# A change to a kernel

A Trainium2 kernel in raw Bass. Each change is traced through the code before it is run; then its result is given, and at the end why.

## The inputs

From the reference program:

~~~python
kernel_name = 'mk_conv_seq_d2_conv_nchw256_r2_6fe9de'
~~~

The reference program's inputs, by name, type and shape:

~~~text
x: float32 [8, 128, 32, 32]
L0_conv_norm_w: float32 [128]
L0_conv_norm_b: float32 [128]
L0_conv_wq: float32 [128, 128]
L0_conv_bq: float32 [128]
L0_conv_wk: float32 [128, 128]
L0_conv_bk: float32 [128]
L0_conv_wv: float32 [128, 128]
L0_conv_bv: float32 [128]
L0_conv_wp: float32 [128, 128]
L0_conv_bp: float32 [128]
L1_conv_w1: float32 [49, 32]
L1_conv_b1: float32 [32]
L1_conv_w2: float32 [32, 3]
L1_conv_b2: float32 [3]
L1_conv_wr: float32 [128, 128]
~~~

## The kernel

This version passes the check below. Parts that the changes do not touch are left out, as marked.

~~~python
from contextlib import ExitStack
import numpy as np
import concourse.bass as bass
from concourse import mybir
F32 = mybir.dt.float32
F32R = mybir.dt.float32r
ALU = mybir.AluOpType
ACT = mybir.ActivationFunctionType
AX = mybir.AxisListType
B, C, SIDE = 8, 128, 32
N = SIDE * SIDE
P = 128
HALF = 512
TILES = N // P
GROUPS = 16
GN_EPS = 1e-6
SCALE = float(C) ** -0.5
# ... lines 18 to 64 left out
def shape_tables():
# ... lines 66 to 74 left out
    for a in range(-r, r + 1):
# ... lines 76 to 79 left out
        o.append(z.T @ (dft.conj().T @ wrapped @ dft) @ z)
# ... lines 81 to 102 left out
    for c in range(2):
        for hl in range(16):
            for a in range(NZ):
                for q in range(NZ):
                    v = z[16 * c + hl, a]
                    syn[hl * NZ + q, T_PR + c * P + a * NZ + q] = v
                    for half in (0, LO):
                        syn[half + a * NZ + q, T_EX + c * CH + hl * NZ + q] = -v
    for third in (0, K_MID, K_LO):
        syn[third:third + NF, T_COS:T_COS + N] = \
# ... lines 113 to 126 left out
    for i, (a, b) in enumerate(taps):
# ... lines 128 to 137 left out
def attention_filter_kernel(nc, x, norm_w, norm_b, wq, bq, wk, bk, wv, bv, wp, bp, w1, b1, w2, b2,
                            wr, xt, ana, syn, gam, misc, out):
    x_v = x.rearrange("b c h w -> b c (h w)")
    out_v = out.rearrange("b c h w -> c b (h w)")
    with ExitStack() as ctx:
        def sb(name, shape, dt=F32):
            return ctx.enter_context(nc.sbuf_tensor(name, shape, dt))
        def sem(name):
            return ctx.enter_context(nc.semaphore(name))
        X = sb("X", [P, B * N])
        T = sb("T", [P, N])
        XTF = sb("XTF", [P, N])
        HNH, HNL = sb("HNH", [P, N], F32R), sb("HNL", [P, N], F32R)
        QH, QL = sb("QH", [P, N], F32R), sb("QL", [P, N], F32R)
        KH, KL = sb("KH", [P, N], F32R), sb("KL", [P, N], F32R)
        VH, VL = sb("VH", [P, TILES, P], F32R), sb("VL", [P, TILES, P], F32R)
        E = sb("E", [P, 4 * N])
        ETH = sb("ETH", [P, 2 * TILES * HALF], F32R)
        ETL = sb("ETL", [P, 2 * TILES * HALF], F32R)
        XTH, XTL = sb("XTH", [P, TILES, P], F32R), sb("XTL", [P, TILES, P], F32R)
        R = sb("R", [P, B * UR])
        ANH, ANL = sb("ANH", [P, UW], F32R), sb("ANL", [P, UW], F32R)
        MISC = sb("MISC", [P, M_END])
        WRAW = E[:, 0:5 * P].rearrange("p (i c) -> p i c", i=5)
        WT = E[:, 5 * P:9 * P].rearrange("p (i c) -> p i c", i=4)
        WPT = E[:, 9 * P:10 * P]
        WH, WL = sb("WH", [P, 4, P], F32R), sb("WL", [P, 4, P], F32R)
        VEC = sb("VEC", [P, 6])
# ... lines 166 to 171 stand in the diff
        GA, GB = sb("GA", [P, 1]), sb("GB", [P, 1])
        GAO = sb("GAO", [P, 1])
        MINUS_HALF, ONE = sb("MINUS_HALF", [P, 1]), sb("ONE", [P, 1])
        UNUSED = sb("UNUSED", [P, 1])
        NMX, RS, RI = sb("NMX", [P, 2]), sb("RS", [P, 4]), sb("RI", [P, 4])
        W1, B1, W2 = sb("W1", [NK, HID]), sb("B1", [HID, 1]), sb("W2", [HID, 3])
        B2 = sb("B2", [NK, 3])
        C25, W1S, HIDV = sb("C25", [NF, B]), sb("W1S", [NF, HID]), sb("HIDV", [HID, B])
        ML = sb("ML", [NK, ML_END, B])
        FR = R[:, :].rearrange("p (b u) -> p b u", b=B)[:, :, UO + 2 * CH:UO + UA]
        K = sb("K", [NK, B])
        K3 = sb("K3", [K_ROWS, 2 * B], F32R)
        PS = ctx.enter_context(nc.psum_tensor("PS", [P, 8 * HALF], F32))
        eye = MISC[:, M_EYE:M_EYE + P]
        avg = MISC[:, M_AVG:M_AVG + P]
        QI, KI, VI, RI_ = 0, 1, 2, 3
        def s_bank(t):
            return PS[:, (t % 2) * N:(t % 2 + 1) * N]
        def bank(i, n=HALF, parts=P):
            return PS[0:parts, i * HALF:i * HALF + n]
# ... lines 192 to 197 stand in the diff
        def carve(n):
            a = at[0]
            at[0] += n
            return ETH[:, a:a + n], ETL[:, a:a + n]
# ... lines 202 to 205 left out
        VTH, VTL = carve(4 * P)
        GH, GL = carve(4 * CH)
        ZH, ZL = carve(N)
        KB = carve(P)[0]
# ... lines 210 to 215 stand in the diff
        G3S = T[0:NK, 7 * P:8 * P]
        GC = T[0:CH, 5 * P:5 * P + B * 4 * NZ]
# ... lines 218 to 224 stand in the diff
            p_s v_mx a_exp v_ri g_scl p_tr a_hi v_lo
            p_pv v_x1 g_x1 p_xt a_xh v_xl p_u a_ur
            v_m2 a_mag p_c25 v_c25 p_hid v_hid p_par v_ml v_n2 a_nr a_lam v_ex a_ex p_sum v_k
            p_k3 a_k3 v_k3 g_g3z a_gam g_gam p_g v_g a_sh v_syl
# ... lines 229 to 232 left out
        def passes(hi1, lo1, hi2, lo2):
            return ((hi1, hi2), (hi1, lo2), (lo1, hi2))
# ... lines 235 to 249 left out
        def is_later(n):
            return not isinstance(n, int) or n > 0
        @block.sync
        def _(sp):
# ... lines 254 to 256 left out
            sp.wait_ge(s["d_vec"], 16 * 6)
# ... lines 258 to 264 left out
            for b in range(1, B):
                sp.dma_start(X[:, b * N:(b + 1) * N], x_v[b]).then_inc(s["d_xs"], 16)
# ... lines 267 to 277 left out
            with sp.Fori(0, B - 1) as b:
                sp.wait_ge(s["v_o"], 2 * b + 2)
                sp.dma_start(out_v[:, bass.ds(b, 1), :], X[:, bass.ds(b * N, N)])\
                    .then_inc(s["d_out"], 16)
            for h in range(2):
                half = slice(h * HALF, (h + 1) * HALF)
                sp.wait_ge(s["v_o"], 2 * (B - 1) + h + 1)
                sp.dma_start(out_v[:, B - 1, half], X[:, (B - 1) * N + h * HALF:][:, 0:HALF])\
# ... lines 286 to 288 left out
        def _(pe):
            def mm(o, a, b_, start, stop):
                return pe.matmul(o, a, b_, start=start, stop=stop)
            pe.wait_ge(s["d_misc"], 16)
            def group_norm_mean(n, bk_):
                pe.wait_ge(s["v_st"], 3 * n + 3)
                mm(bank(bk_)[:, GN1_AT:GN1_AT + 1], avg, MV[:, 0:1], True, True)\
                    .then_inc(s["p_gn1"], 1)
            def group_norm_variance(n, bk_):
                pe.wait_ge(s["v_gn"], 6 * n + 2)
                mm(bank(bk_)[:, GN2_AT:GN2_AT + 1], avg, GD[:], True, True).then_inc(s["p_gn2"], 1)
            group_norm_mean(0, PV_BANK)
            pe.wait_ge(s["d_w"], 16 * 3)
            pe.wait_ge(s["d_w2"], 16 * 2)
            for slot, i in enumerate((0, 1, 3, 4)):
                ins = pe.transpose(bank(MISC_BANK)[:, slot * P:(slot + 1) * P], WRAW[:, i, :], eye)
            ins.then_inc(s["p_wt"], 1)
            group_norm_variance(0, PV_BANK)
            pe.wait_ge(s["v_wpt"], 1)
            pe.wait_ge(s["v_gn"], 3)
            pe.wait_ge(s["d_vec"], 16 * 6)
            mm(bank(PV_BANK)[:, 0:P], WRAW[:, 2, :], WPT, True, True)
# ... lines 311 to 323 stand in the diff
                                                      HNH[:, h * HALF:(h + 1) * HALF],
# ... lines 325 to 337 stand in the diff
                                 r[:, h * HALF:(h + 1) * HALF], n == 0, n == 2)
                ins.then_inc(s["p_s"], 1)
            def transposes(b, t):
                pe.wait_ge(s["g_scl"], TILES * b + t + 1)
                for k in range(2):
                    if is_later(b) or t > 0:
                        pe.wait_ge(s["v_lo"], 2 * (TILES * b + t) + k - 1)
                    for j in range(4):
                        c0 = (t % 4) * N + (4 * k + j) * P
                        ins = pe.transpose(bank(ET_BANK + k)[:, j * P:(j + 1) * P],
                                           E[:, c0:c0 + P], eye)
                    ins.then_inc(s["p_tr"], 1)
            def values(b, h, c, pv=PV_BANK):
                if c == 0:
                    pe.wait_ge(s["v_lo"], 16 * b + 8 * h + 8)
                    if pv == PV_BANK and (is_later(b) or h > 0):
# ... lines 354 to 358 left out
                for j in (2 * c, 2 * c + 1):
                    e0 = (h * TILES + j) * HALF
                    for n, (a, r) in enumerate(passes(VH[:, j, :], VL[:, j, :],
                                                      ETH[:, e0:e0 + HALF], ETL[:, e0:e0 + HALF])):
                        ins = mm(bank(pv), a, r, j == 0 and n == 0, j == TILES - 1 and n == 2)
# ... lines 364 to 367 left out
            def out_project(p, h, nxt):
                pe.wait_ge(s["v_ol"], 2 * p + h + 1)
                if h == 0:
                    if is_later(p):
                        pe.wait_ge(s["a_ur"], p + 1)
                else:
                    pe.wait_ge(s["v_xl"], 2 * p + 1)
                    if nxt:
                        pe.wait_ge(s["v_gn"], 6 * p + 15)
                d_ = slice(h * HALF, (h + 1) * HALF)
                for n, (a, r) in enumerate(passes(WH[:, VI, :], WL[:, VI, :],
                                                  HNH[:, d_], HNL[:, d_])):
                    ins = mm(bank(MISC_BANK), a, r, n == 0, n == 2)
                ins.then_inc(s["p_op"], 1)
            def x1_transposes(p, h):
                pe.wait_ge(s["v_x1"], 2 * p + h + 1)
                for j in range(4):
                    c0 = h * HALF + j * P
                    ins = pe.transpose(bank(MISC_BANK)[:, j * P:(j + 1) * P], T[:, c0:c0 + P], eye)
                ins.then_inc(s["p_xt"], 1)
            def features(t, o):
                start, width, at = ana_cols(t)
                cols = slice(start, start + width)
                for n, (a, r) in enumerate(passes(XTH[:, t, :], XTL[:, t, :],
# ... lines 392 to 395 left out
            def analysis(p):
                pe.wait_ge(s["v_xl"], 2 * p + 2)
                pe.wait_ge(s["g_al"], 1)
# ... lines 399 to 401 left out
            def rt(n):
                pe.wait_ge(s["g_rst"], 2 * n + 2)
                if is_later(n):
# ... lines 405 to 407 left out
                for i, c in enumerate((1, 2, 3, 0)):
# ... lines 409 to 411 left out
            def r3(n, after_mix=True):
# ... lines 413 to 417 left out
                for c in range(2):
                    w = slice(T_PR + c * P, T_PR + (c + 1) * P)
                    d_ = slice((2 + c) * P, (3 + c) * P)
                    for a, r in passes(SYH[0:CH, w], SYL[0:CH, w], RTH[0:CH, d_], RTL[0:CH, d_]):
                        ins = mm(bank(5)[:, 0:P], a, r, m == 0, m == 5)
                        m += 1
                ins.then_inc(s["p_r3"], 1)
            def v3(n):
                pe.wait_ge(s["a_r3"], n + 1)
                pe.wait_ge(s["v_g3s"], n + 1)
                mm(bank(5)[:, P:2 * P], G3S, R3S, True, True).then_inc(s["p_v3"], 1)
            def vt(n):
                pe.wait_ge(s["v_gl"], n + 1)
                for i in range(4):
                    d_ = slice(i * P, (i + 1) * P)
                    g = slice(i * CH, (i + 1) * CH)
                    jobs = list(passes(GH[0:CH, g], GL[0:CH, g], RTH[0:CH, d_], RTL[0:CH, d_]))
                    if i >= 2:
                        if i == 2:
                            pe.wait_ge(s["v_v3l"], n + 1)
                        w = slice(T_EX + (i - 2) * CH, T_EX + (i - 1) * CH)
                        jobs += [(SYH[:, w], V3), (SYL[0:NK, w], V3[0:NK, :])]
                    for m, (a, r) in enumerate(jobs):
                        ins = mm(bank(6)[0:CH, d_], a, r, m == 0, m == len(jobs) - 1)
                ins.then_inc(s["p_vt"], 1)
            def khat(n, h):
# ... lines 444 to 446 left out
                if is_later(n):
                    pe.wait_ge(s["a_kh2"], 2 * n + h - 1)
                w = slice(T_COS + h * HALF, T_COS + (h + 1) * HALF)
                mm(bank(2 + h), KB[0:K_ROWS, :], SYH[0:K_ROWS, w], True, True)\
                    .then_inc(s["p_kh"], 1)
            def z(b, h):
                pe.wait_ge(s["v_vtl"], b + 1)
                jobs = []
                d_ = slice((2 + h) * P, (3 + h) * P)
                for a, r in passes(VTH[0:CH, d_], VTL[0:CH, d_], SYH[0:CH, T_U2:T_U2 + HALF],
                                   SYL[0:CH, T_U2:T_U2 + HALF]):
                    jobs.append((bank(h), a, r))
                w = slice(T_U1 + h * 256, T_U1 + (h + 1) * 256)
                grid = bank(h).rearrange("c (h w) -> c h w", w=SIDE)
                for i in range(2):
                    d_ = slice(i * P, (i + 1) * P)
                    for a, r in passes(VTH[0:CH, d_], VTL[0:CH, d_], SYH[0:CH, w], SYL[0:CH, w]):
                        jobs.append((grid[:, :, 16 * i:16 * (i + 1)], a,
                                     r.rearrange("c (h w) -> c h w", w=16)))
                for m, (o, a, r) in enumerate(jobs):
                    ins = mm(o, a, r, m == 0, m == len(jobs) - 1)
                ins.then_inc(s["p_z"], 1)
            def mix(b, h, last=False):
# ... lines 470 to 473 left out
                if is_later(b):
                    pe.wait_ge(s["v_o"], 2 * b + h - 1)
                d_ = slice(h * HALF, (h + 1) * HALF)
                for m, (a, r) in enumerate(passes(WH[:, RI_, :], WL[:, RI_, :],
                                                  ZH[:, d_], ZL[:, d_])):
                    ins = mm(bank(MIX_BANK[h]), a, r, m == 0, m == 2)
                ins.then_inc(s["p_o"], 1)
# ... lines 481 to 489 stand in the diff
                        values(p, 0, 2)
                    if cur:
                        if t >= 2:
                            pe.wait_ge(s["a_exp"], TILES * b + t - 1)
# ... lines 494 to 505 left out
                            x1_transposes(p, 0)
                        if t == 4:
                            values(p, 1, 2, pv=pv)
# ... lines 509 to 514 stand in the diff
                    if t == 4:
                        if prev:
                            pe.wait_ge(s["v_xl"], 2 * p + 1)
                        if cur:
# ... lines 519 to 527 left out
                    if t == 6:
                        if prev:
                            out_project(p, 1, nxt)
                        if cur:
                            if not prev:
                                pe.wait_ge(s["v_w1s"], 1)
# ... lines 534 to 539 left out
                        if prev:
                            x1_transposes(p, 1)
                        if cur:
                            values(b, 0, 1)
# ... lines 544 to 549 stand in the diff
                        project(b + 1, KI, "p_k", N)
                    if prev:
                        analysis(p)
                else:
# ... lines 554 to 561 left out
            for b in range(B):
                ins = mm(A[0:NF, b:b + 1], R[:, b * UR + UO + 2 * CH + NF:b * UR + UO + UA],
# ... lines 564 to 566 left out
            mm(D[0:HID, 0:B], W1S[:], C25[:], True, True).then_inc(s["p_hid"], 1)
            pe.wait_ge(s["v_hid"], 1)
            for j in range(3):
                ins = mm(A[0:NK, 32 + j * B:32 + (j + 1) * B],
                         W2[:, j:j + 1].broadcast_to([HID, NK]), HIDV[:], True, True)
            ins.then_inc(s["p_par"], 1)
            def kernel_and_borders():
                pe.wait_ge(s["a_ex"], 1)
                mm(A[0:NK, 64:64 + B], MISC[0:NK, M_ONES:M_ONES + NK], ML[:, ML_K, :], True, True)\
                    .then_inc(s["p_sum"], 1)
                pe.wait_ge(s["v_k"], 1)
                for g, w in enumerate((M_SEL, M_SELT)):
                    ins = mm(A[0:K_ROWS, K3_AT + g * B:K3_AT + (g + 1) * B],
# ... lines 580 to 584 left out
                for i in range(2 * NZ):
                    ins = mm(bank(5)[0:CH, i * 2 * B:(i + 1) * 2 * B],
# ... lines 587 to 589 left out
                for i in range(NK):
                    ins = mm(bank(4)[0:NK, i * B:(i + 1) * B], GAM3R[:, i * NK:(i + 1) * NK],
# ... lines 592 to 601 left out
            def step(i, more):
                z(i, 0)
                if more:
                    r3(i + 1, after_mix=is_later(i))
# ... lines 606 to 611 left out
                mix(i, 0, last=more == 0)
                if more > 1:
                    rt(i + 2)
                mix(i, 1, last=more == 0)
# ... lines 616 to 622 stand in the diff
                act.dma_start(VEC[:, i:i + 1], v.rearrange("(c a) -> c a", a=1))\
                    .then_inc(s["d_vec"], 16)
# ... lines 625 to 634 stand in the diff
            def value_hi(b, k, prev):
                act.wait_ge(s["d_xt"], 16 * b + 16)
                if prev and k == 0:
                    act.wait_ge(s["p_vf"], b)
                if prev and k == 1:
                    act.wait_ge(s["p_pv"], 2 * b)
                act.activation(VH[:, 4 * k:4 * k + 4, :], xt_half(k), ACT.Copy)\
                    .then_inc(s["a_vh"], 1)
            def out_hi(p, h, pv=PV_BANK):
                act.wait_ge(s["p_pv"], 2 * p + h + 1)
# ... lines 645 to 653 stand in the diff
            def project_hi(dst, base, bias, done, out_sem, b):
                for h in range(2):
                    act.wait_ge(s[done], 2 * b + h + 1)
# ... lines 657 to 662 stand in the diff
                               bias=NMX[:, t % 2:t % 2 + 1],
                               accum_out=RS[:, t % 4:t % 4 + 1]).then_inc(s["a_exp"], 1)
            def et_hi(b, t):
                h, i = t // 4, t % 4
                et = ETH[:, :].rearrange("p (h j n) -> p h j n", h=2, j=TILES)
                for k in range(2):
                    act.wait_ge(s["p_tr"], 2 * (TILES * b + t) + k + 1)
                    act.activation(et[:, h, 4 * k:4 * k + 4, i * P:(i + 1) * P],
                                   bank(ET_BANK + k).rearrange("p (j n) -> p j n", j=4),
                                   ACT.Copy).then_inc(s["a_hi"], 1)
            def misc_hi(dst, done, n, out_sem):
                act.wait_ge(s[done], n)
                act.activation(dst, bank(MISC_BANK).rearrange("p (j n) -> p j n", j=4), ACT.Copy)\
                    .then_inc(s[out_sem], 1)
            def k_hi(n):
                if is_later(n):
# ... lines 679 to 681 left out
                act.activation(KB[0:K_ROWS, :], K3[:, bass.ds(n, 1)].bitcast(F32)
                               .broadcast_to([K_ROWS, P]), ACT.Copy).then_inc(s["a_kbh"], 1)
            def g_hi(n):
                act.wait_ge(s["v_gf"], n + 1)
                if is_later(n):
                    act.wait_ge(s["p_vt"], n)
                act.activation(GH[0:CH, :], GF[0:CH, :], ACT.Copy).then_inc(s["a_gh"], 1)
            def khat_copy(n, h):
                act.wait_ge(s["p_kh"], 2 * n + h + 1)
                if is_later(n):
                    act.wait_ge(s["g_kx"], 2 * n + h - 1)
                act.activation(KHAT[:, h * HALF:(h + 1) * HALF], bank(2 + h), ACT.Copy)\
                    .then_inc(s["a_kh2"], 1)
            def copy(dst, src, done, n, out_sem):
                act.wait_ge(s[done], n)
                act.activation(dst, src, ACT.Copy).then_inc(s[out_sem], 1)
            def z_hi(b, h):
                d_ = slice(h * HALF, (h + 1) * HALF)
                copy(ZH[:, d_], ZF[:, d_], "v_z", 2 * b + h + 1, "a_zh")
# ... lines 701 to 707 left out
                copy(VTH[0:CH, :], bank(6, HALF, CH), "p_vt", n + 1, "a_vth")
            def image(b, cur, prev, nxt):
                p = b - 1
                if not cur:
# ... lines 712 to 720 stand in the diff
                        misc_hi(XTH[:, 0:4, :], "p_xt", 2 * p + 1, "a_xh")
                    if cur and t >= 2:
                        et_hi(b, t - 2)
                    if prev and t == 1:
# ... lines 725 to 728 left out
                    if t == 2 and not cur:
                        act.wait_ge(s["d_syn"], 32)
                        act.wait_ge(s["p_pv"], 2 * p + 1)
                        act.activation(SYH[:, 0:T_COS], SYF, ACT.Copy).then_inc(s["a_sh"], 1)
                        act.activation(SYH[:, T_COS:T_END], COSF[:], ACT.Copy)\
# ... lines 734 to 748 left out
                if nxt:
                    project_hi(QH, 0, BQS[:, 0:1], "p_q", "a_qh", b + 1)
                    project_hi(KH, N, VEC[:, 3:4], "p_k", "a_kh", b + 1)
                if prev:
                    act.wait_ge(s["p_u"], p + 1)
                    act.activation(R[:, bass.ds(p * UR, UR)],
                                   bank(MISC_BANK if cur else LAST_U_BANK, UR), ACT.Copy)\
# ... lines 756 to 764 left out
            act.activation(GAMR, GAMS, ACT.Copy).then_inc(s["a_gam"], 1)
            def roots():
# ... lines 767 to 769 left out
                act.activation(GAM3R, GAM3S, ACT.Copy).then_inc(s["a_gam"], 1)
            def first():
                roots()
                act.wait_ge(s["v_ex"], 1)
                act.activation(ML[:, ML_K, :], ML[:, ML_E, :], ACT.Exp, scale=-1.0)\
                    .then_inc(s["a_ex"], 1)
                act.wait_ge(s["p_k3"], 1)
                act.activation(K3[:], bank(6)[0:K_ROWS, K3_AT:K3_AT + 2 * B], ACT.Copy)\
# ... lines 778 to 805 left out
        def _(dve):
            TT, TS, STT = dve.tensor_tensor, dve.tensor_scalar, dve.scalar_tensor_tensor
            def stats(n):
                for h in range(2):
                    dve.bn_stats(STAT[:, 6 * h:6 * h + 6], X[:, bass.ds(n * N + h * HALF, HALF)])\
                        .then_inc(s["v_st"], 1)
                dve.wait_ge(s["v_st"], 3 * n + 2)
            def stats_end():
                dve.bn_aggr(MV[:], STAT[:]).then_inc(s["v_st"], 1)
            def group_norm_a(n, bk_):
                dve.wait_ge(s["p_gn1"], n + 1)
                TT(GM[:], bank(bk_)[:, GN1_AT:GN1_AT + 1], MV[:, 0:1], ALU.subtract)\
                    .then_inc(s["v_gn"], 1)
                dve.wait_ge(s["v_gn"], 6 * n + 1)
                TS(GD[:], GM[:], GM[:, 0:1], MV[:, 1:2], ALU.mult, ALU.add)\
                    .then_inc(s["v_gn"], 1)
            def group_norm_b(n, bk_):
                dve.wait_ge(s["p_gn2"], n + 1)
                TS(GS[:], bank(bk_)[:, GN2_AT:GN2_AT + 1], GN_EPS, None, ALU.add)\
                    .then_inc(s["v_gn"], 1)
            def group_norm_c(n):
                if is_later(n):
                    dve.wait_ge(s["v_gao"], n)
                    dve.wait_ge(s["p_bv"], n)
                dve.wait_ge(s["g_gn"], n + 1)
                TS(GA[:], GD[:], VEC[:, 0:1], None, ALU.mult).then_inc(s["v_gn"], 1)
                dve.wait_ge(s["v_gn"], 6 * n + 4)
                TS(GS[:], GM[:], MV[:, 0:1], GA[:, 0:1], ALU.add, ALU.mult)\
                    .then_inc(s["v_gn"], 1)
                dve.wait_ge(s["v_gn"], 6 * n + 5)
                TS(GB[:], GS[:], -1.0, VEC[:, 1:2], ALU.mult, ALU.add).then_inc(s["v_gn"], 1)
                dve.wait_ge(s["v_gn"], 6 * n + 6)
            def bias_of(n):
# ... lines 839 to 877 stand in the diff
                    dve.wait_ge(s[done], 2 * b + h + 1)
# ... lines 879 to 884 stand in the diff
                    .then_inc(s["v_mx"], 1)
            def row_sum(b, t):
                dve.wait_ge(s["a_exp"], TILES * b + t + 1)
                dve.reciprocal(RI[:, t % 4:t % 4 + 1], RS[:, t % 4:t % 4 + 1])\
                    .then_inc(s["v_ri"], 1)
            def et_lo(b, t):
                h, i = t // 4, t % 4
                etl, eth = (e[:, :].rearrange("p (h j n) -> p h j n", h=2, j=TILES)
                            for e in (ETL, ETH))
                for k in range(2):
                    dve.wait_ge(s["a_hi"], 2 * (TILES * b + t) + k + 1)
                    part = (slice(None), h, slice(4 * k, 4 * k + 4), slice(i * P, (i + 1) * P))
                    TT(etl[part], bank(ET_BANK + k).rearrange("p (j n) -> p j n", j=4),
                       eth[part].bitcast(F32), ALU.subtract).then_inc(s["v_lo"], 1)
            def misc_lo(lo, hi, done, n, out_sem):
                dve.wait_ge(s[done], n)
                TT(lo, bank(MISC_BANK).rearrange("p (j n) -> p j n", j=4), hi.bitcast(F32),
                   ALU.subtract).then_inc(s[out_sem], 1)
            def out_lo(p, h, pv=PV_BANK):
                d_ = slice(h * HALF, (h + 1) * HALF)
                dve.wait_ge(s["a_oh"], 2 * p + h + 1)
                STT(out=HNL[:, d_], in0=bank(pv), scalar=GAO[:, 0:1],
                    in1=HNH[:, d_].bitcast(F32), op0=ALU.mult, op1=ALU.subtract)\
                    .then_inc(s["v_ol"], 1)
            def residual(p, h):
# ... lines 910 to 912 left out
                STT(out=T[:, h * HALF:(h + 1) * HALF], in0=bank(MISC_BANK),
                    scalar=BV[:, bass.ds(p, 1)], in1=X[:, bass.ds(p * N + h * HALF, HALF)],
                    op0=ALU.add, op1=ALU.add).then_inc(s["v_x1"], 1)
            def lo(dst, full, hi, done, n, out_sem):
                dve.wait_ge(s[done], n)
                TT(dst, full, hi.bitcast(F32), ALU.subtract).then_inc(s[out_sem], 1)
            def g_full(n):
                if is_later(n):
                    dve.wait_ge(s["v_gl"], n)
                gc = GC[:, bass.ds(n * 4 * NZ, 4 * NZ)]
                TT(GF[0:CH, :].rearrange("p (c w q) -> p c w q", c=4, w=16),
                   gc.rearrange("p (c a q) -> p c a q", c=4, a=1).broadcast_to([CH, 4, 16, NZ]),
                   MISC[0:CH, M_MASK:M_MASK + 16].rearrange("p (c w q) -> p c w q", c=1, q=1)
                   .broadcast_to([CH, 4, 16, NZ]), ALU.mult).then_inc(s["v_gf"], 1)
            def g3_copy(n):
                if is_later(n):
# ... lines 929 to 941 left out
            def z_sum(b, h):
                d_ = slice(h * HALF, (h + 1) * HALF)
                dve.wait_ge(s["p_z"], 2 * b + h + 1)
                dve.wait_ge(s["g_kx"], 2 * b + h + 1)
                if is_later(b):
                    dve.wait_ge(s["g_zl"], 2 * b + h - 1)
                TT(ZF[:, d_], bank(h), KX[:, d_], ALU.add).then_inc(s["v_z"], 1)
            def z_lo_last(h):
                d_ = slice(h * HALF, (h + 1) * HALF)
                lo(ZL[:, d_], ZF[:, d_], ZH[:, d_], "a_zh", 2 * (B - 1) + h + 1, "v_zl")
            def result(b, h):
                dve.wait_ge(s["p_o"], 2 * b + h + 1)
                xs = X[:, bass.ds(b * N + h * HALF, HALF)]
                TT(xs, bank(MIX_BANK[h]), xs, ALU.add).then_inc(s["v_o"], 1)
# ... lines 956 to 963 stand in the diff
                        residual(p, 0)
                    if prev and t == 4:
                        misc_lo(XTL[:, 0:4, :], XTH[:, 0:4, :], "a_xh", 2 * p + 1, "v_xl")
                    if cur and t == 6:
                        if prev:
                            dve.wait_ge(s["v_ol"], 2 * b)
                        dve.tensor_copy(GAO[:], GA[:]).then_inc(s["v_gao"], 1)
                    if cur:
                        row_max(b, t)
                    if nxt and t == 6:
                        group_norm_c(b + 1)
# ... lines 975 to 978 left out
                    if nxt and t == 2:
                        dve.wait_ge(s["d_xs"], 16 * (B - 1))
                        stats(b + 1)
                    if nxt and t == 5:
                        group_norm_b(b + 1, MISC_BANK)
# ... lines 984 to 996 left out
                        if not cur:
                            rt_lo(0)
                        out_lo(p, 1, pv)
                    if nxt and t == 6:
# ... lines 1001 to 1006 stand in the diff
                            .then_inc(s["v_w1s"], 1)
                    if t == 2 and not cur:
                        dve.wait_ge(s["a_sh"], 2)
                        TT(SYL[:, 0:T_COS], SYF, SYH[:, 0:T_COS].bitcast(F32), ALU.subtract)\
                            .then_inc(s["v_syl"], 1)
                        mid = SYH[K_MID:K_LO, T_COS:T_END]
                        TT(mid, COSF[K_MID:K_LO, :], mid.bitcast(F32),
                           ALU.subtract).then_inc(s["v_syl"], 1)
# ... lines 1015 to 1018 left out
                if nxt:
                    project_lo(QL, QH, 0, BQS[:, 0:1], "a_qh", "v_ql", b + 1)
                    project_lo(KL, KH, N, VEC[:, 3:4], "a_kh", "v_kl", b + 1)
# ... lines 1022 to 1024 left out
            TT(FR, FR, FR, ALU.mult).then_inc(s["v_m2"], 1)
            dve.wait_ge(s["v_m2"], 1)
            TT(FR[:, :, 0:NF], FR[:, :, 0:NF], FR[:, :, NF:2 * NF], ALU.add)\
# ... lines 1028 to 1031 left out
            TS(HIDV[:], D[0:HID, 0:B], B1[:, 0:1], 0.0, ALU.add, ALU.max).then_inc(s["v_hid"], 1)
# ... lines 1033 to 1042 left out
            def params():
                dve.wait_ge(s["p_par"], 1)
                for j, row in enumerate((ML_P, ML_P + 1, ML_P2)):
                    small(TS(ML[:, row, :], A[0:NK, 32 + j * B:32 + (j + 1) * B], B2[:, j:j + 1],
                             None, ALU.add))
                settle()
            def mlp_kernel():
                small(STT(out=m(ML_ABS, 2), in0=m(ML_P, 2), scalar=-1.0, in1=m(ML_P, 2),
                          op0=ALU.mult, op1=ALU.max))
# ... lines 1052 to 1054 left out
                small(TS(m(ML_TINY), m(ML_BIG), 1e-36, None, ALU.is_lt))
                small(TS(m(ML_RB), m(ML_BIG), 1e-36, None, ALU.max))
# ... lines 1057 to 1059 left out
                small(TT(m(ML_S, 4), m(ML_P, 4), wide(ML_RB, 4), ALU.mult))
                settle()
                p1 = ML[:, ML_S + 1:ML_S + 4:2, :]
                small(TT(p1, p1, wide(ML_TINY, 2), ALU.add))
                settle()
                small(TT(m(ML_SQ, 2), m(ML_S, 2), m(ML_S, 2), ALU.mult))
                settle()
                TT(m(ML_N2), m(ML_SQ), m(ML_SQ + 1), ALU.add).then_inc(s["v_n2"], 1)
                small(TS(m(ML_GE), m(ML_S + 1), 0.0, None, ALU.is_lt))
                small(TS(m(ML_GE + 1), m(ML_S + 1), 0.0, None, ALU.is_ge))
                small(TS(m(ML_SGN), m(ML_S), 0.0, None, ALU.is_ge))
                settle()
                small(TS(m(ML_SGN), m(ML_SGN), 2.0, -1.0, ALU.mult, ALU.add))
                dve.wait_ge(s["a_nr"], 1)
                small(TT(m(ML_M), m(ML_A + 1), m(ML_NR), ALU.add))
                settle()
                small(TT(m(ML_D), m(ML_M), m(ML_A), ALU.subtract))
                small(TT(m(ML_NN), m(ML_M), m(ML_M), ALU.mult))
                settle()
                small(TT(m(ML_SC, 2), m(ML_GE, 2), wide(ML_D, 2), ALU.mult))
                small(TT(m(ML_NN), m(ML_NN), m(ML_SQ), ALU.add))
                settle()
                small(TT(m(ML_SC, 2), m(ML_SC, 2), wide(ML_A, 2), ALU.add))
                small(dve.reciprocal(m(ML_RN), m(ML_NN)))
                settle()
                small(TT(m(ML_SC), m(ML_SC), m(ML_SGN), ALU.mult))
                settle()
                x_, y_ = MISC[0:NK, M_XY:M_XY + 1], MISC[0:NK, M_XY + 1:M_XY + 2]
                small(TS(m(ML_UV, 2), m(ML_SC, 2), x_, None, ALU.mult))
                dve.wait_ge(s["a_lam"], 1)
                small(TS(m(ML_L2), m(ML_LAM), KEPS, None, ALU.add))
                settle()
                small(STT(out=m(ML_UV), in0=m(ML_SC + 1), scalar=y_, in1=m(ML_UV), op0=ALU.mult,
                          op1=ALU.subtract))
                small(STT(out=m(ML_UV + 1), in0=m(ML_SC), scalar=y_, in1=m(ML_UV + 1),
                          op0=ALU.mult, op1=ALU.add))
                small(dve.reciprocal(m(ML_L2), m(ML_L2)))
                settle()
                small(STT(out=m(ML_LAM, 2), in0=m(ML_LAM, 2), scalar=2.0, in1=m(ML_LAM, 2),
                          op0=ALU.mult, op1=ALU.mult))
                small(TT(m(ML_UV, 2), m(ML_UV, 2), m(ML_UV, 2), ALU.mult))
                settle()
                small(dve.reciprocal(m(ML_LAM, 2), m(ML_LAM, 2)))
                small(TT(m(ML_UV, 2), m(ML_UV, 2), wide(ML_RN, 2), ALU.mult))
                settle()
                small(TT(m(ML_UV, 2), m(ML_UV, 2), m(ML_LAM, 2), ALU.mult))
                settle()
                TT(m(ML_E), m(ML_UV), m(ML_UV + 1), ALU.add).then_inc(s["v_ex"], 1)
                dve.wait_ge(s["p_sum"], 1)
                small(TS(ML[:, ML_RS, :], A[0:NK, 64:64 + B], KEPS, None, ALU.add))
# ... lines 1110 to 1112 left out
                TT(K[:], ML[:, ML_K, :], ML[:, ML_RS, :], ALU.mult).then_inc(s["v_k"], 1)
# ... lines 1114 to 1166 left out
        def _(pool):
            TT = pool.tensor_tensor
            pool.memset(MINUS_HALF[:], -0.5).then_inc(s["g_one"], 1)
            pool.memset(ONE[:], 1.0).then_inc(s["g_one"], 1)
            pool.memset(UNUSED[:], 0.0).then_inc(s["g_zero"], 1)
            pool.memset(GAO[:], 1.0).then_inc(s["g_x1"], 1)
            pool.wait_ge(s["g_one"], 1)
            def rstd(n):
                pool.wait_ge(s["v_gn"], 6 * n + 3)
                TT(GD[:], GS[:], MINUS_HALF[:], ALU.pow).then_inc(s["g_gn"], 1)
            def hn_lo(b):
                pool.wait_ge(s["a_hh"], b + 2)
                for h in range(2):
                    d_ = slice(h * HALF, (h + 1) * HALF)
                    TT(HNL[:, d_], XTF[:, d_], HNH[:, d_].bitcast(F32), ALU.subtract)\
                        .then_inc(s["g_hl"], 1)
            def value_lo(b, k):
# ... lines 1184 to 1190 stand in the diff
                pool.wait_ge(s["v_ri"], TILES * b + t + 1)
                e = E[:, (t % 4) * N:(t % 4 + 1) * N]
                TT(e, e, RI[:, t % 4:t % 4 + 1].broadcast_to([P, N]), ALU.mult)\
                    .then_inc(s["g_scl"], 1)
            def keep_x1(p, h):
                pool.wait_ge(s["v_x1"], 2 * p + h + 1)
                pool.tensor_copy(X[:, bass.ds(p * N + h * HALF, HALF)],
                                 T[:, h * HALF:(h + 1) * HALF]).then_inc(s["g_x1"], 1)
            def rst(n):
                if is_later(n):
# ... lines 1201 to 1208 left out
            def k_x1(n, h):
                d_ = slice(h * HALF, (h + 1) * HALF)
                pool.wait_ge(s["a_kh2"], 2 * n + h + 1)
                if is_later(n):
                    pool.wait_ge(s["v_z"], 2 * n + h - 1)
                TT(KX[:, d_], KHAT[:, d_], X[:, bass.ds(n * N + h * HALF, HALF)], ALU.mult)\
                    .then_inc(s["g_kx"], 1)
            def z_lo(b, h):
                d_ = slice(h * HALF, (h + 1) * HALF)
                pool.wait_ge(s["a_zh"], 2 * b + h + 1)
                TT(ZL[:, d_], ZF[:, d_], ZH[:, d_].bitcast(F32), ALU.subtract)\
                    .then_inc(s["g_zl"], 1)
            def image(b, cur, prev, nxt):
                p = b - 1
                for t in range(TILES):
# ... lines 1224 to 1231 left out
                    if nxt and t == 5:
                        rstd(b + 1)
                    if cur:
                        scale(b, t)
# ... lines 1236 to 1243 left out
            for n, (full, part) in enumerate(((GAMS, GAMR), (GAM3S, GAM3R))):
# ... lines 1245 to 1250 left out
                TT(mid, full[K_MID:K_LO, :], mid.bitcast(F32), ALU.subtract)\
# ... lines 1252 to 1287 left out
~~~

## The check

Each version is built for the chip and then run in the instruction-level simulator with its race detector on. The run must end, and the outputs must be finite and agree with the reference within bounds. A version can fail by a data race, a semaphore race, a deadlock, NaN or inf, wrong values, a read of memory that it has not written, or a refusal by the build. The simulator fills memory that was never written with NaN and refuses most reads of bytes that still belong to an earlier tile.

## Change 1, to the kernel above

~~~diff
--- before.py
+++ after.py
@@ -166,6 +166,7 @@
         WVF = sb("WVF", [P, P])
         BQS, BVP = sb("BQS", [P, 1]), sb("BVP", [P, 1])
         BV = sb("BV", [P, B])
+        BQK0 = sb("BQK0", [P, 2])
         STAT = sb("STAT", [P, 12])
         MV = sb("MV", [P, 2])
         GM, GD, GS = sb("GM", [P, 1]), sb("GD", [P, 1]), sb("GS", [P, 1])
@@ -192,6 +193,7 @@
         ET_BANK, PV_BANK, MISC_BANK = 4, 6, 7
         K3_AT = 96
         GN1_AT, GN2_AT, GN3_AT, W1S_AT = 256, 288, 304, 320
+        BQK_AT = 384
         LAST_PV_BANK, LAST_U_BANK = 0, 1
         MIX_BANK = (5, 7)
         at = [0]
@@ -210,6 +212,7 @@
         GAM3R, GAMR = carve(NK * NK)
         GAM3R, GAMR = GAM3R[0:K_ROWS, :], GAMR[0:K_ROWS, 0:GAM]
         GAMS, GAM3S = E[0:K_ROWS, 0:GAM], E[0:K_ROWS, GAM:GAM + NK * NK]
+        W0H, W0L = (e[:, 0:2 * P].rearrange("p (i c) -> p i c", i=2) for e in (ETH, ETL))
         KHAT, KX, ZF, GF = E[:, 0:N], E[:, N:2 * N], E[:, 2 * N:3 * N], E[:, 3 * N:3 * N + 4 * CH]
         RST = T[:, 0:4 * P]
         R3S = T[0:NK, 4 * P:5 * P]
@@ -218,7 +221,7 @@
         G3C = E[0:NK, 3 * N + 4 * CH:3 * N + 4 * CH + B * NK]
         names = """
             d_x0 d_xs d_xt d_w d_w2 d_vec d_misc d_ana d_syn d_mlp d_gam d_out
-            g_one g_zero p_wt v_wpt v_wt p_bvp v_bvp v_bqs a_wh v_wl a_ah g_al p_w1s v_w1s a_root
+            d_x0b g_x0l v_wvf p_gb v_bq0 v_wl0 a_wh0 g_one g_zero p_wt v_wpt v_wt p_bvp v_bvp v_bqs a_wh v_wl a_ah g_al p_w1s v_w1s a_root
             v_st p_gn1 p_gn2 v_gn g_gn v_t a_hh v_hl g_hl
             p_q a_qh v_ql p_k a_kh v_kl p_vf a_vh g_vl
             a_oh v_ol p_op p_bv v_bv v_gao
@@ -311,13 +314,13 @@
             mm(bank(PV_BANK)[:, P:P + 1], WPT, VEC[:, 4:5], True, True).then_inc(s["p_bvp"], 1)
             def group_norm_bias(n):
                 pe.wait_ge(s["v_gn"], 6 * n + 6)
+                if not is_later(n):
+                    pe.wait_ge(s["v_wvf"], 1)
                 mm(bank(MISC_BANK)[:, GN3_AT:GN3_AT + 1], WVF[:], GB[:], True, True)\
                     .then_inc(s["p_bv"], 1)
             def project(of, w, done, base):
                 for h in range(2):
-                    if base == 0 and not is_later(of):
-                        pe.wait_ge(s["v_hl"], h + 1)
-                    elif base == 0:
+                    if base == 0:
                         pe.wait_ge(s["g_hl"], 2 * of + h - 1)
                     o = PS[:, base + h * HALF:base + (h + 1) * HALF]
                     for n, (a, r) in enumerate(passes(WH[:, w, :], WL[:, w, :],
@@ -325,13 +328,36 @@
                                                       HNL[:, h * HALF:(h + 1) * HALF])):
                         ins = mm(o, a, r, n == 0, n == 2)
                     ins.then_inc(s[done], 1)
+            def project_first(w, done, base, h):
+                bk_ = base + h * HALF
+                d_ = slice(h * HALF, (h + 1) * HALF)
+                pe.wait_ge(s["a_wh0"], 1)
+                pe.wait_ge(s["a_hh"], h + 1)
+                for n, (a, r) in enumerate(passes(W0H[:, w, :], W0L[:, w, :],
+                                                  HNH[:, d_], HNL[:, d_])):
+                    if n == 1:
+                        pe.wait_ge(s["g_x0l"], h + 1)
+                    if n == 2:
+                        pe.wait_ge(s["v_wl0"], 1)
+                    ins = mm(PS[:, bk_:bk_ + HALF], a, r, n == 0, n == 2)
+                ins.then_inc(s[done], 1)
+            def bias_first():
+                pe.wait_ge(s["v_gn"], 6)
+                for w in (QI, KI):
+                    ins = mm(bank(PV_BANK)[:, BQK_AT + w:BQK_AT + w + 1], WT[:, w, :], GB[:],
+                             True, True)
+                ins.then_inc(s["p_gb"], 1)
             def scores(b, t):
                 q0 = slice(t * P, (t + 1) * P)
                 for n, (a, r) in enumerate(passes(QH[:, q0], QL[:, q0], KH, KL)):
-                    if t == 0 and n == 0:
+                    if t == 0 and n == 0 and not is_later(b):
+                        pe.wait_ge(s["v_kl"], 2)
+                    elif t == 0 and n == 0:
                         pe.wait_ge(s["v_ql"], 2 * b + 2)
                         pe.wait_ge(s["a_kh"], 2 * b + 2)
-                    if t == 0 and n == 1:
+                    if t == 1 and n == 0 and not is_later(b):
+                        pe.wait_ge(s["v_ql"], 2)
+                    if t == 0 and n == 1 and is_later(b):
                         pe.wait_ge(s["v_kl"], 2 * b + 2)
                     for h in range(2):
                         ins = mm(s_bank(t)[:, h * HALF:(h + 1) * HALF], a,
@@ -481,9 +507,11 @@
             def image(b, cur, prev, nxt):
                 p = b - 1
                 if not prev:
-                    pe.wait_ge(s["v_wl"], 1)
-                    project(0, QI, "p_q", 0)
-                    project(0, KI, "p_k", N)
+                    project_first(QI, "p_q", N, 0)
+                    bias_first()
+                    project_first(KI, "p_k", 0, 0)
+                    project_first(KI, "p_k", 0, 1)
+                    project_first(QI, "p_q", N, 1)
                 pv = PV_BANK if cur else LAST_PV_BANK
                 for t in range(TILES):
                     if prev and t == 0:
@@ -509,6 +537,7 @@
                     else:
                         if t == 3:
                             pe.wait_ge(s["d_mlp"], 16 * 4)
+                            pe.wait_ge(s["v_bvp"], 1)
                             mm(bank(PV_BANK)[0:NF, W1S_AT:W1S_AT + HID],
                                MISC[0:NK, M_SEL:M_SEL + NF], W1[:], True, True)\
                                 .then_inc(s["p_w1s"], 1)
@@ -544,6 +573,8 @@
                 if cur:
                     transposes(b, 6)
                     if nxt:
+                        if not prev:
+                            pe.wait_ge(s["v_wl"], 1)
                         pe.wait_ge(s["a_exp"], TILES * b + TILES - 1)
                         project(b + 1, QI, "p_q", 0)
                         pe.wait_ge(s["a_exp"], TILES * b + TILES)
@@ -616,7 +647,8 @@
             synthesis(first, step, pe)
         @block.scalar
         def _(act):
-            act.dma_start(X[:, 0:N], x_v[0]).then_inc(s["d_x0"], 16)
+            for done, half in (("d_x0", slice(0, HALF)), ("d_x0b", slice(HALF, N))):
+                act.dma_start(X[:, half], x_v[0][:, half]).then_inc(s[done], 16)
             for i, w in ((3, wp), (2, wv)):
                 act.dma_start(WRAW[:, i, :], w).then_inc(s["d_w2"], 16)
             for i, v in enumerate((norm_w, norm_b, bq, bk, bv, bp)):
@@ -625,10 +657,8 @@
             act.wait_ge(s["g_one"], 2)
             act.wait_ge(s["g_zero"], 1)
             act.activation(UNUSED[:], ONE[:], ACT.Exp).then_inc(s["a_root"], 1)
-            act.wait_ge(s["v_wt"], 4)
-            act.activation(WH[:], WT, ACT.Copy).then_inc(s["a_wh"], 1)
             def hn_hi(b, prev):
-                act.wait_ge(s["v_t"], b + 2)
+                act.wait_ge(s["v_t"], b + 1)
                 if prev:
                     act.wait_ge(s["p_op"], 2 * b - 2)
                 act.activation(HNH[:], XTF[:], ACT.Copy).then_inc(s["a_hh"], 1)
@@ -645,9 +675,15 @@
                 act.activation(HNH[:, h * HALF:(h + 1) * HALF], bank(pv), ACT.Identity,
                                scale=GAO[:, 0:1]).then_inc(s["a_oh"], 1)
             for h in range(2):
-                act.wait_ge(s["v_t"], h + 1)
-                act.activation(HNH[:, h * HALF:(h + 1) * HALF], T[:, h * HALF:(h + 1) * HALF],
+                act.wait_ge(s["d_x0b" if h else "d_x0"], 16)
+                act.activation(HNH[:, h * HALF:(h + 1) * HALF], X[:, h * HALF:(h + 1) * HALF],
                                ACT.Copy).then_inc(s["a_hh"], 1)
+            act.wait_ge(s["v_wt"], 2)
+            act.wait_ge(s["v_gn"], 4)
+            act.activation(W0H, WT[:, 0:2, :], ACT.Identity, scale=GA[:, 0:1])\
+                .then_inc(s["a_wh0"], 1)
+            act.wait_ge(s["v_wt"], 4)
+            act.activation(WH[:], WT, ACT.Copy).then_inc(s["a_wh"], 1)
             act.wait_ge(s["d_ana"], 16)
             act.activation(ANH[:, 0:UA], R[:, 0:UA], ACT.Copy).then_inc(s["a_ur"], 1)
             act.activation(ANH[:, UA:UW], R[:, UA:UW], ACT.Copy).then_inc(s["a_ah"], 1)
@@ -657,6 +693,11 @@
                     act.activation(dst[:, h * HALF:(h + 1) * HALF],
                                    PS[:, base + h * HALF:base + (h + 1) * HALF], ACT.Identity,
                                    bias=bias).then_inc(s[out_sem], 1)
+            def project_hi_first(dst, base, i, done, out_sem, h):
+                act.wait_ge(s[done], h + 1)
+                act.activation(dst[:, h * HALF:(h + 1) * HALF],
+                               PS[:, base + h * HALF:base + (h + 1) * HALF], ACT.Identity,
+                               bias=BQK0[:, i:i + 1]).then_inc(s[out_sem], 1)
             def exp(b, t):
                 act.wait_ge(s["v_mx"], TILES * b + t + 1)
                 act.activation(E[:, (t % 4) * N:(t % 4 + 1) * N], s_bank(t), ACT.Exp,
@@ -712,9 +753,11 @@
                     act.wait_ge(s["a_root"], 1)
                     act.activation(UNUSED[:], ONE[:], ACT.Sqrt).then_inc(s["a_root"], 1)
                 if not prev:
-                    act.wait_ge(s["v_bqs"], 1)
-                    project_hi(QH, 0, BQS[:, 0:1], "p_q", "a_qh", b)
-                    project_hi(KH, N, VEC[:, 3:4], "p_k", "a_kh", b)
+                    act.wait_ge(s["v_bq0"], 2)
+                    project_hi_first(QH, N, 0, "p_q", "a_qh", 0)
+                    project_hi_first(KH, 0, 1, "p_k", "a_kh", 0)
+                    project_hi_first(KH, 0, 1, "p_k", "a_kh", 1)
+                    project_hi_first(QH, N, 0, "p_q", "a_qh", 1)
                 pv = PV_BANK if cur else LAST_PV_BANK
                 for t in range(TILES):
                     if prev and t == 4:
@@ -839,39 +882,45 @@
                 dve.wait_ge(s["p_bv"], n + 1)
                 TT(BV[:, n:n + 1] if isinstance(n, int) else BV[:, bass.ds(n, 1)],
                    bank(MISC_BANK)[:, GN3_AT:GN3_AT + 1], BVP[:], ALU.add).then_inc(s["v_bv"], 1)
-            dve.wait_ge(s["d_x0"], 16)
-            stats(0)
+            for h in range(2):
+                dve.wait_ge(s["d_x0b" if h else "d_x0"], 16)
+                dve.bn_stats(STAT[:, 6 * h:6 * h + 6], X[:, h * HALF:(h + 1) * HALF])\
+                    .then_inc(s["v_st"], 1)
+            dve.wait_ge(s["v_st"], 2)
             stats_end()
             group_norm_a(0, PV_BANK)
             dve.wait_ge(s["p_wt"], 1)
             mb = bank(MISC_BANK)
             dve.tensor_copy(WPT, mb[:, 2 * P:3 * P]).then_inc(s["v_wpt"], 1)
+            group_norm_b(0, PV_BANK)
             TS(WT[:, QI, :], mb[:, 0:P], SCALE, None, ALU.mult).then_inc(s["v_wt"], 1)
             dve.tensor_copy(WT[:, KI, :], mb[:, P:2 * P]).then_inc(s["v_wt"], 1)
+            dve.wait_ge(s["d_vec"], 16 * 6)
+            group_norm_c(0)
+            dve.wait_ge(s["a_wh0"], 1)
+            for i in range(2):
+                STT(out=W0L[:, i, :], in0=WT[:, i, :], scalar=GA[:, 0:1],
+                    in1=W0H[:, i, :].bitcast(F32), op0=ALU.mult, op1=ALU.subtract)\
+                    .then_inc(s["v_wl0"], 1)
             dve.tensor_copy(WT[:, RI_, :], mb[:, 3 * P:4 * P]).then_inc(s["v_wt"], 1)
-            group_norm_b(0, PV_BANK)
-            dve.wait_ge(s["p_bvp"], 1)
-            dve.tensor_copy(WT[:, VI, :], bank(PV_BANK)[:, 0:P]).then_inc(s["v_wt"], 1)
-            dve.tensor_copy(WVF[:], bank(PV_BANK)[:, 0:P])
-            dve.wait_ge(s["d_vec"], 16 * 6)
-            TT(BVP[:], bank(PV_BANK)[:, P:P + 1], VEC[:, 5:6], ALU.add).then_inc(s["v_bvp"], 1)
             TS(BQS[:], VEC[:, 2:3], SCALE, None, ALU.mult).then_inc(s["v_bqs"], 1)
-            group_norm_c(0)
+            dve.wait_ge(s["v_bqs"], 1)
+            dve.wait_ge(s["p_gb"], 1)
+            for i, b_ in enumerate((BQS[:], VEC[:, 3:4])):
+                TT(BQK0[:, i:i + 1], bank(PV_BANK)[:, BQK_AT + i:BQK_AT + i + 1], b_, ALU.add)\
+                    .then_inc(s["v_bq0"], 1)
+            def weights_end():
+                dve.tensor_copy(WT[:, VI, :], bank(PV_BANK)[:, 0:P]).then_inc(s["v_wt"], 1)
+                dve.tensor_copy(WVF[:], bank(PV_BANK)[:, 0:P]).then_inc(s["v_wvf"], 1)
+                TT(BVP[:], bank(PV_BANK)[:, P:P + 1], VEC[:, 5:6], ALU.add)\
+                    .then_inc(s["v_bvp"], 1)
+                dve.wait_ge(s["a_wh"], 1)
+                TT(WL[:], WT, WH[:].bitcast(F32), ALU.subtract).then_inc(s["v_wl"], 1)
+                dve.wait_ge(s["v_bvp"], 1)
             def hn(b):
                 dve.wait_ge(s["g_vl"], 2 * b)
                 TS(XTF[:], X[:, bass.ds(b * N, N)], GA[:], GB[:],
                    ALU.mult, ALU.add).then_inc(s["v_t"], 1)
-            for h in range(2):
-                d_ = slice(h * HALF, (h + 1) * HALF)
-                TS(T[:, d_], X[:, d_], GA[:], GB[:], ALU.mult, ALU.add).then_inc(s["v_t"], 1)
-            dve.wait_ge(s["a_wh"], 1)
-            TT(WL[:], WT, WH[:].bitcast(F32), ALU.subtract).then_inc(s["v_wl"], 1)
-            for h in range(2):
-                d_ = slice(h * HALF, (h + 1) * HALF)
-                dve.wait_ge(s["a_hh"], h + 1)
-                TT(HNL[:, d_], T[:, d_], HNH[:, d_].bitcast(F32), ALU.subtract)\
-                    .then_inc(s["v_hl"], 1)
-            dve.wait_ge(s["v_bvp"], 1)
             def project_lo(dst, hi, base, bias, done, out_sem, b):
                 for h in range(2):
                     d_ = slice(h * HALF, (h + 1) * HALF)
@@ -879,6 +928,12 @@
                     STT(out=dst[:, d_], in0=PS[:, base + h * HALF:base + (h + 1) * HALF],
                         scalar=bias, in1=hi[:, d_].bitcast(F32), op0=ALU.add, op1=ALU.subtract)\
                         .then_inc(s[out_sem], 1)
+            def project_lo_first(dst, hi, base, i, done, out_sem, h):
+                d_ = slice(h * HALF, (h + 1) * HALF)
+                dve.wait_ge(s[done], h + 1)
+                STT(out=dst[:, d_], in0=PS[:, base + h * HALF:base + (h + 1) * HALF],
+                    scalar=BQK0[:, i:i + 1], in1=hi[:, d_].bitcast(F32), op0=ALU.add,
+                    op1=ALU.subtract).then_inc(s[out_sem], 1)
             def row_max(b, t):
                 dve.wait_ge(s["p_s"], TILES * b + t + 1)
                 dve.tensor_reduce(NMX[:, t % 2:t % 2 + 1], s_bank(t), AX.X, ALU.max, negate=True)\
@@ -956,8 +1011,11 @@
             def image(b, cur, prev, nxt):
                 p = b - 1
                 if not prev:
-                    project_lo(QL, QH, 0, BQS[:, 0:1], "a_qh", "v_ql", b)
-                    project_lo(KL, KH, N, VEC[:, 3:4], "a_kh", "v_kl", b)
+                    dve.wait_ge(s["v_bq0"], 2)
+                    project_lo_first(QL, QH, N, 0, "a_qh", "v_ql", 0)
+                    project_lo_first(KL, KH, 0, 1, "a_kh", "v_kl", 0)
+                    project_lo_first(KL, KH, 0, 1, "a_kh", "v_kl", 1)
+                    project_lo_first(QL, QH, N, 0, "a_qh", "v_ql", 1)
                 pv = PV_BANK if cur else LAST_PV_BANK
                 for t in range(TILES):
                     if prev and t == 3:
@@ -1001,6 +1059,8 @@
                         hn(b + 1)
                     if prev and t == 6:
                         residual(p, 1)
+                    if not prev and t == 1:
+                        weights_end()
                     if not prev and t == 3:
                         dve.wait_ge(s["p_w1s"], 1)
                         dve.tensor_copy(W1S[:], bank(PV_BANK)[0:NF, W1S_AT:W1S_AT + HID])\
@@ -1184,7 +1244,13 @@
                 pool.wait_ge(s["a_vh"], 2 * b + k + 1)
                 TT(VL[:, 4 * k:4 * k + 4, :], xt_half(k),
                    VH[:, 4 * k:4 * k + 4, :].bitcast(F32), ALU.subtract).then_inc(s["g_vl"], 1)
-            rstd(0)
+            for h in range(2):
+                d_ = slice(h * HALF, (h + 1) * HALF)
+                pool.wait_ge(s["a_hh"], h + 1)
+                TT(HNL[:, d_], X[:, d_], HNH[:, d_].bitcast(F32), ALU.subtract)\
+                    .then_inc(s["g_x0l"], 1)
+                if h == 0:
+                    rstd(0)
             pool.wait_ge(s["a_ah"], 1)
             TT(ANL[:], R[:, 0:UW], ANH[:].bitcast(F32), ALU.subtract).then_inc(s["g_al"], 1)
             def scale(b, t):
~~~

### Trace

1. Hunks in order.
- BQK0 [P,2] is new in SBUF. BQK_AT = 384 names columns of PV bank 6. W0H/W0L overlay the first 256 columns of ETH/ETL.
- Semaphores d_x0b, g_x0l, v_wvf, p_gb, v_bq0, v_wl0 and a_wh0 are added.
- PE: `group_norm_bias` waits v_wvf. `project` loses its v_hl branch. `project_first` and `bias_first` are new, and the waits of `scores` change. `image` issues Q0, bias, K0, K1, Q1, then later waits v_bvp and v_wl.
- ACT: x[0] loads in two halves and the early WH copy moves. `hn_hi` waits b + 1. HNH comes from X, W0H is added, and the first projection moves to `project_hi_first`.
- DVE: the prologue is reordered. The VI, WVF, BVP and WL work moves into `weights_end`, called in `image` at t == 1. The T halves are removed and `project_lo_first` is added.
- Pool: HNL is made from X in halves, with `rstd(0)` after the first half.

2. Overlay W0H/W0L. The writers are ACT's scaled Identity and DVE's STT; PE reads inside `project_first`. The next writer of ETH is `et_hi(0, 0)`, after p_tr. PE transposes are issued after the `project_first` matmuls, and the Trainium skill's TensorE page states that matmuls start and complete in program order. `et_lo` follows a_hi. The overlay is therefore covered.

3. Input halves. The HNH write for h=0 waits d_x0, and h=1 waits d_x0b. Pool's HNL subtraction waits a_hh h + 1, which implies the same X half is loaded. DVE's bn_stats waits each half, then v_st 2. PE reads HNH after a_hh and HNL after g_x0l. Each byte is written before its read.

4. Prologue chain for GA. `group_norm_a` gives v_gn 2, PE's variance matmul gives p_gn2, and `group_norm_b` gives v_gn 3. Pool reaches `rstd(0)` after a_hh 1, which depends only on d_x0 and ACT's early waits. GD is overwritten after p_gn2 was met, so PE has finished reading it. `group_norm_c(0)` then raises v_gn to 4, 5 and 6. No cycle lies here.

5. W0H and W0L. ACT waits v_wt 2 (QI, KI) and v_gn 4, then raises a_wh0. DVE waits a_wh0 1, which implies its own WT writes finished, and emits two v_wl0 increments. PE's third pass waits only `pe.wait_ge(s["v_wl0"], 1)`. But the third pass takes lo1 with hi2, so for w = KI it reads W0L[:, 1], finished at v_wl0 2. Does something else cover it? KI projections follow `bias_first`, which waits v_gn 6 only, before the STTs. In `passes` order, n == 1 is hi1, lo2 and n == 2 is lo1, hi2. So KI's pass reads W0L[:, 1] with only count 1 guaranteed. Do other waits transitively cover it? g_x0l comes from Pool, unrelated to the second STT; a_hh does not either.

6. That leaves a question: is the second STT ordered before KI's read? v_wl0 = 1 comes from the first STT, and the second is issued right after it. A wait for 1 orders nothing about the second. The simulator may report this as a race if both instructions execute. Whether the second STT and the K0 pass overlap depends on timing, but the missing order is visible.

7. PV bank. The product matmuls wait v_gn 3, after DVE's read of GN2. `bias_first` writes columns 384 and 385; DVE reads them after p_gb 1. Later `weights_end` reads columns 0:P+1 with no p_bvp wait, yet DVE has already passed p_gb, and the p_bvp matmul precedes it on PE. Its WVF matmul reader waits v_wvf. W1S writes wait v_bvp, the last PV read. These close.

8. WH and v_wt. Increments on DVE: QI gives 1, KI gives 2, RI gives 3. The fourth is `dve.tensor_copy(WT[:, VI, :], ...)`, now inside `weights_end`. ACT, before any image, executes `act.wait_ge(s["v_wt"], 4)` and then the WH copy. ACT's `project_hi_first` calls stand later in its stream, in `image`.

9. DVE's path to `weights_end`. `image(0)` first runs `project_lo_first(QL, QH, N, 0, "a_qh", "v_ql", 0)`, which waits a_qh >= 1. Only ACT's `project_hi_first` for image 0 raises a_qh from 0. `weights_end` comes after all four of those calls, inside the t loop at t = 1. So ACT holds at v_wt 4 with the value 3, and DVE holds at a_qh 1 with the value 0. Could the helper be called elsewhere? The printed call sits under `if not prev and t == 1`, and the definition alone does not execute. The cycle closes on every schedule.

10. `hn_hi` count. The T halves no longer raise v_t, so `hn(1)` gives v_t 1, `hn(2)` gives 2. The wait fell from b + 2 to b + 1. The call is left out, but the p_op wait of 2b − 2 and the `hn_lo` wait of a_hh b + 2 fit an argument naming the image prepared. For image 1 the wait would be 2 against a count of 1. This would be a second block, never reached behind step 9.

11. How far the engines get. PE's `project_first` needs only a_wh0, a_hh, g_x0l and v_wl0, so it can complete Q0, K0, K1 and Q1, then waits in `scores` for v_kl 2. Pool stops at a_ah 1, which ACT raises after the WH copy. All four compute engines stand still.

12. Does step 5 come first? When DVE issues the STTs, PE must still pass Q0's third matmul, the two bias matmuls and K0's first two passes before reading W0L[:, 1]. The bias matmuls wait v_gn 6, already met. Two 512-column passes separate the reads, so on time the second STT has probably landed, but nothing names that order. A detector working by order could flag it before the stall. The ACT–DVE cycle is certain on any schedule, and the forecast ranks it above the possible race: a hang in the first image, with v_wt stuck at 3.

Verdict before the run: it deadlocks (chance of passing: 2 in 100).

### Result

The version failed with a data race.

~~~text
RaceCondition: Single-core race (core 0)
READ(ETL) without proper synchronization with prior op WRITE(ETL) which is DVE instruction #14, but this READ is only synchronized with DVE instructions through #13.
Prior Instruction I-2081 : DVE TensorScalarPtr out=[dt.float32r@ETL_set+128:[[8192, 128], [1, 128]]] in=[dt.float32@E_set+768:[[4096, 128], [1, 128]], dt.float32@GA_set:[[1, 128], [1, 1]], dt.float32@ETH_set+128:[[8192, 128], [1, 128]]] op0=AluOpType.mult reverse0=False op1=AluOpType.subtract reverse1=False apply_transpose=False is_tensor_scalar_addr=False is_scalar_tensor_tensor=True is_tensor_tensor_scan=False negate_second_output=False  update:S[v_wl0]++1
Current Instruction I-154 :  PE Matmult wait:S[v_wl0]>=1 out=[dt.float32@PS_set:[[4096, 128], [1, 512]]] in=[dt.float32r@HNH_set:[[1024, 128], [1, 512]], dt.float32r@ETL_set+128:[[8192, 128], [1, 128]]] start_tensor_calc=False stop_tensor_calc=True tile_size=(128, 128) tile_position=(0, 0)  update:S[p_k]++1
~~~

## Trying a fix

Step 5: `I-154`, K0's third pass, reads `W0L[:, 1]` at `v_wl0` 1, covering DVE #13, not #14; it needs `w + 1`. Steps 8 to 10 also hold: defer `WH` and `weights_end` past the first projections but before `exp(0, 0)` overwrites `WT`, and `hn_hi` needs `b`.

~~~diff
--- before.py
+++ after.py
@@ -339,5 +339,5 @@
                         pe.wait_ge(s["g_x0l"], h + 1)
                     if n == 2:
-                        pe.wait_ge(s["v_wl0"], 1)
+                        pe.wait_ge(s["v_wl0"], w + 1)
                     ins = mm(PS[:, bk_:bk_ + HALF], a, r, n == 0, n == 2)
                 ins.then_inc(s[done], 1)
@@ -659,5 +659,5 @@
             act.activation(UNUSED[:], ONE[:], ACT.Exp).then_inc(s["a_root"], 1)
             def hn_hi(b, prev):
-                act.wait_ge(s["v_t"], b + 1)
+                act.wait_ge(s["v_t"], b)
                 if prev:
                     act.wait_ge(s["p_op"], 2 * b - 2)
@@ -683,6 +683,4 @@
             act.activation(W0H, WT[:, 0:2, :], ACT.Identity, scale=GA[:, 0:1])\
                 .then_inc(s["a_wh0"], 1)
-            act.wait_ge(s["v_wt"], 4)
-            act.activation(WH[:], WT, ACT.Copy).then_inc(s["a_wh"], 1)
             act.wait_ge(s["d_ana"], 16)
             act.activation(ANH[:, 0:UA], R[:, 0:UA], ACT.Copy).then_inc(s["a_ur"], 1)
@@ -759,4 +757,6 @@
                     project_hi_first(KH, 0, 1, "p_k", "a_kh", 1)
                     project_hi_first(QH, N, 0, "p_q", "a_qh", 1)
+                    act.wait_ge(s["v_wt"], 4)
+                    act.activation(WH[:], WT, ACT.Copy).then_inc(s["a_wh"], 1)
                 pv = PV_BANK if cur else LAST_PV_BANK
                 for t in range(TILES):
@@ -1017,4 +1017,5 @@
                     project_lo_first(KL, KH, 0, 1, "a_kh", "v_kl", 1)
                     project_lo_first(QL, QH, N, 0, "a_qh", "v_ql", 1)
+                    weights_end()
                 pv = PV_BANK if cur else LAST_PV_BANK
                 for t in range(TILES):
@@ -1060,6 +1061,4 @@
                     if prev and t == 6:
                         residual(p, 1)
-                    if not prev and t == 1:
-                        weights_end()
                     if not prev and t == 3:
                         dve.wait_ge(s["p_w1s"], 1)
~~~

K's third pass now waits for the second STT. ACT raises both `a_qh` counts before it waits `v_wt` 4, and DVE finishes reading `WT` before `row_max(0, 0)` can release `exp(0, 0)`. Removing two `v_t` increments makes `b` the old condition exactly. The remaining risk is a left-out wait on a removed count or on the old order; no printed wait shows one. Chance of passing: 82 in 100.

The patched version passed the check.

The pass confirms the order in `w + 1`; no run tested the moved `WH` and `weights_end` or `hn_hi` alone, and the patched version was not run on a chip. The patch cures the race. `weights_end` was already past the first projections: it was not deferred, but moved ahead of the first `row_max`. Raising `v_wt` 4 from a `VI` copy ahead of `project_lo_first` would also break the cycle, but the `WL` line reads `WT` too and would still have to come before the first `row_max`. Of `WT`, `exp(0, 0)` overwrites only columns up to 1023; `RI_` lies beyond.

## Why change 1 failed

A wait for 1 orders nothing after the first increment; this follows from the message and the code. Before the change one `WL` write and one `v_wl` wait covered all slices.

The chip has the same gap: the Trainium skill's architecture page calls unsynced access to the same memory by independent engines a real hazard. Q0's last pass, the bias matmuls and two K0 passes stand between, so timing would likely hide it (not run).

The trace in hindsight. Steps 5 and 6 found the fault, but step 6 softened it to "may report". Step 12 then ranked it below the hang, weighing elapsed time and a stall certain on every schedule.

The check goes by order, and the missing order is equally certain on every schedule. Step 11 itself says PE "can complete Q0, K0, K1 and Q1" before it stops, so the K0 read happens whether or not ACT and DVE are stuck. Joining steps 6 and 11 gave the answer.

The cycle in steps 8 and 9 stands in the printed code, and step 10's short count follows once two `v_t` increments are gone, with the call itself left out. Neither was run alone; the patched version removes both. The trace missed that `weights_end` at `t == 1` follows `row_max(0, 0)`, which releases `exp(0, 0)` onto `E` columns that hold part of `WT`; this was not run alone either.

To carry over. When one buffer is filled by a loop with one increment per slice, check that the wait before each slice's read reaches that slice's count, or that something else orders the read after that write. When a missing order and a deadlock are both found, ask whether the unordered read is reached before the engines stall.
